# A change to a kernel

A Trainium2 kernel in Tile for eight cores. Each change is traced through the code before it is run; then its result is given, and at the end why.

## The inputs

From the reference program:

~~~python
kernel_name = 'mk_metaformer_d1_conv_nchw512_c7bd1d'
~~~

The reference program's inputs, by name, type and shape, before any split over the cores:

~~~text
x: bfloat16 [8, 512, 32, 32]
L0_conv_Wq: bfloat16 [512, 512]
L0_conv_bq: bfloat16 [512]
L0_conv_Wk: bfloat16 [512, 512]
L0_conv_bk: bfloat16 [512]
L0_conv_Wv: bfloat16 [512, 512]
L0_conv_bv: bfloat16 [512]
L0_conv_Wo: bfloat16 [512, 512]
L0_conv_bo: bfloat16 [512]
L0_ffn_Wa: bfloat16 [3, 160, 160]
L0_ffn_ba: bfloat16 [3, 160]
L0_ffn_Ws: bfloat16 [3, 160, 160]
L0_ffn_bs: bfloat16 [3, 160]
~~~

## The kernel

This version passes the check below.

~~~python
from concourse import bass, mybir
from concourse.kernels.custom_comms.operand import get_peer_info
from concourse.masks import make_identity
F32 = mybir.dt.float32
BF = mybir.dt.bfloat16
FP16 = mybir.dt.float16
I32 = mybir.dt.int32
AF = mybir.ActivationFunctionType
ALU = mybir.AluOpType
AX = mybir.AxisListType
ENG = mybir.EngineType
MAGIC = 12582912.0
RC_LO, RC_HI = 1e-25, 1e28
CORES = ("core_a", "core_b", "hbm")
CT_ORDER = [0, 2, 3, 1]
def input_shard_spec():
    return {"x": (CORES, None, None, None)}
def chip_cores(arm):
    by_rank = {}
    k = int(arm) - int(arm) % 8
    for p in range(8):
        other = type(arm)(k + p, n=512)
        by_rank[other.logical % 8] = other.pa
    return by_rank
def kernel(tc, ins, outs):
    nc = tc.nc
    with (
        tc.sbuf_pool(name="keep", bufs=1) as keep,
        tc.sbuf_pool(name="work", bufs=2) as work,
        tc.psum_pool(name="ps_s", bufs=2) as ps_s,
        tc.psum_pool(name="ps_o", bufs=2) as ps_o,
        tc.psum_pool(name="ps_m", bufs=2) as ps_m,
    ):
        every = [keep.tile([128, 7, 4, 512], BF, name=f"every{p}") for p in range(2)]
        early_cm = tc.sbuf_pool(name="early", bufs=1)
        with tc.collective(
            replica_groups=[list(range(8))], shared_outs=[e[:] for e in every], sems=6
        ) as cc:
            with tc.manual_schedule(engines={ENG.PE}):
                _body(tc, nc, ins, outs, keep, work, ps_s, ps_o, ps_m, every, cc, early_cm)
def _body(tc, nc, ins, outs, keep, work, ps_s, ps_o, ps_m, every, cc, early_cm):
    early = early_cm.__enter__()
    nc.scalar.preload_act_table_set("natural_log_exp_and_others")
    x = keep.tile([128, 4, 1024], BF, name="x")
    xd = ins["x"][0].rearrange("(t p) h w -> p t (h w)", p=128)
    for t in range(4):
        nc.sync.dma_start(out=x[:, t, :], in_=xd[:, t, :])
    wnat = {}
    for n in ("Wq", "Wk", "Wv", "Wo"):
        wnat[n] = (keep if n == "Wo" else early).tile([128, 4, 512], BF, name=f"nat{n}")
        if n == "Wo":
            continue
        nc.sync.dma_start(out=wnat[n][:], in_=ins["L0_conv_" + n][:, :].rearrange("(t p) c -> p t c", p=128))
    bq = keep.tile([128, 4], BF, name="bq")
    nc.gpsimd.dma_start(out=bq[:], in_=ins["L0_conv_bq"].rearrange("(t p) -> p t", p=128))
    brow = keep.tile([1, 2, 512], BF, name="brow")
    nc.gpsimd.dma_start(out=brow[:, 0, :], in_=ins["L0_conv_bv"].rearrange("(o c) -> o c", o=1))
    nc.gpsimd.dma_start(out=brow[:, 1, :], in_=ins["L0_conv_bo"].rearrange("(o c) -> o c", o=1))
    ident = keep.tile([128, 128], BF, name="ident")
    make_identity(nc, ident[:])
    ident16 = keep.tile([128, 128], FP16, name="ident16")
    nc.vector.tensor_copy(ident16[:], ident[:])
    mean_c = keep.tile([128, 1], BF, name="mean_c")
    nc.vector.memset(mean_c[:], 1.0 / 512)
    est_w = keep.tile([128, 128], BF, name="est_w")
    nc.vector.memset(est_w[:], -1.35 * 0.125 / 256)
    ones1 = keep.tile([1, 128], BF, name="ones1")
    nc.vector.memset(ones1[:], 1.0)
    ones_p = keep.tile([128, 1], BF, name="ones_p")
    nc.vector.memset(ones_p[:], 1.0)
    warm_src = keep.tile([128, 512], BF, name="warm_src")
    nc.vector.memset(warm_src[:], 0.0)
    def keep_warm(p, n):
        for i in range(n):
            nc.tensor.matmul(p, lhsT=warm_src[:, 0:128], rhs=warm_src[:], start=True, stop=True)
    def moments(sp, k0, n, veps, eps):
        nc.vector.tensor_tensor(out=veps, in0=sp[:, k0:k0 + n, 0], in1=sp[:, k0:k0 + n, 0], op=ALU.mult)
        nc.vector.tensor_tensor(out=veps, in0=sp[:, k0:k0 + n, 1], in1=veps, op=ALU.subtract)
        nc.vector.tensor_scalar(veps, veps, 0.0, eps, op0=ALU.max, op1=ALU.add)
    def repeat_rows(dst, rows, lo, n, width):
        for i in range(n):
            nc.tensor.matmul(dst[:, i // 4, 128 * (i % 4):128 * (i % 4) + 128],
                             lhsT=ident16[0:width, lo + i:lo + i + 1].to_broadcast([width, 128]), rhs=rows,
                             start=i % 4 == 0, stop=i % 4 == 3, skip_group_check=True)
    warm = ps_m.tile([128, 512], F32, name="warm", tag="m")
    keep_warm(warm[:], 8)
    xsq = early.tile([128, 4, 1024], BF, name="xsq")
    for t in range(4):
        nc.vector.tensor_tensor(out=xsq[:, t, :], in0=x[:, t, :], in1=x[:, t, :], op=ALU.mult)
    xn = keep.tile([128, 4, 1024], FP16, name="xn")
    sp_x = ps_o.tile([128, 8, 2], F32, name="sp_x", tag="o")
    for t in range(4):
        for w, src in enumerate((x, xsq)):
            for k in range(8):
                nc.tensor.matmul(sp_x[:, k, w:w + 1], lhsT=src[:, t, 128 * k:128 * k + 128], rhs=mean_c[:],
                                 start=t == 0 and w == 0 and k == 0, stop=t == 3 and w == 1 and k == 7, skip_group_check=True)
    mv_x = early.tile([128, 8, 2], F32, name="mv_x")
    nc.vector.tensor_copy(mv_x[:], sp_x[:])
    veps_x = early.tile([128, 8], F32, name="veps_x")
    moments(mv_x, 0, 8, veps_x[:], 1e-6)
    mr_x = early.tile([128, 16], FP16, name="mr_x")
    nc.vector.tensor_copy(mr_x[:, 0:8], mv_x[:, :, 0])
    nc.scalar.activation(veps_x[:], veps_x[:], AF.Ln)
    nc.scalar.activation(mr_x[:, 8:16], veps_x[:], AF.Exp, scale=-0.5)
    keep_warm(warm[:], 2)
    rows_ps = ps_o.tile([16, 128], FP16, name="rows_ps", tag="o")
    nc.tensor.transpose(rows_ps[:], mr_x[:], ident16[:])
    rows_x = early.tile([16, 128], FP16, name="rows_x")
    nc.vector.tensor_copy(rows_x[:], rows_ps[:])
    m_ps = ps_s.tile([128, 2, 512], F32, name="m_ps", tag="s")
    r_ps = ps_s.tile([128, 2, 512], F32, name="r_ps", tag="s")
    m16 = early.tile([128, 2, 64, 8], FP16, name="m16")
    r16 = early.tile([128, 2, 64, 8], FP16, name="r16")
    def by_par(ap):
        return ap.rearrange("p (cl par e) -> p par cl e", par=2, e=8)
    def normalize_x(par):
        for dst, src in ((m16, m_ps), (r16, r_ps)):
            nc.scalar.activation(dst[:, par], by_par(src[:].rearrange("p a b -> p (a b)"))[:, par], AF.Copy)
        for t in range(4):
            eng = nc.gpsimd if t == 3 else nc.vector
            xc = early.tile([128, 64, 8], FP16, name="xc", bufs=4)
            eng.tensor_tensor(out=xc[:], in0=by_par(x[:, t, :])[:, par], in1=m16[:, par], op=ALU.subtract)
            eng.tensor_tensor(out=xn[:, t, 512 * par:512 * par + 512].rearrange("p (a b) -> p a b", b=8), in0=xc[:], in1=r16[:, par],
                              op=ALU.mult)
    wT = {n: keep.tile([128, 4, 512], BF, name=f"t{n}") for n in ("Wq", "Wk", "Wv", "Wo")}
    def transpose_w(n, ct, on_act):
        p = ps_m.tile([128, 4, 128], BF, name="p", tag="m")
        for ot in range(4):
            nc.tensor.transpose(p[:, ot, :], wnat[n][:, ot, 128 * ct:128 * ct + 128], ident[:])
        dst = wT[n][:, ct, :].rearrange("p (a b) -> p a b", a=4)
        if on_act:
            nc.scalar.activation(dst, p[:], AF.Copy)
        else:
            nc.vector.tensor_copy(dst, p[:])
    bv_rep = keep.tile([128, 512], F32, name="bv_rep")
    bo_rep = keep.tile([128, 512], F32, name="bo_rep")
    xb = keep.tile([128, 4, 1024], BF, name="xb")
    def bias_rows(i):
        p = ps_m.tile([128, 512], F32, name="p", tag="m")
        nc.tensor.matmul(p[:], lhsT=ones1[:], rhs=brow[:, i, :], start=True, stop=True)
        nc.scalar.activation((bv_rep, bo_rep)[i][:], p[:], AF.Copy)
        if i == 1:
            for t in range(4):
                for n in range(2):
                    nc.gpsimd.tensor_tensor(out=xb[:, t, 512 * n:512 * n + 512], in0=x[:, t, 512 * n:512 * n + 512],
                                            in1=bo_rep[:], op=ALU.add)
    qT = [keep.tile([128, 2048], FP16, name=f"qT{par}") for par in range(2)]
    kT = keep.tile([128, 4096], FP16, name="kT")
    v = keep.tile([128, 8, 8, 65], BF, name="v")
    nc.gpsimd.memset(v[:, :, :, 64:65], 1.0)
    def project_q(hp, par, on_act=False):
        p = ps_m.tile([128, 512], F32, name="p", tag="m")
        for t in range(4):
            nc.tensor.matmul(p[:], lhsT=wT["Wq"][:, t, 128 * hp:128 * hp + 128], rhs=xn[:, t, 512 * par:512 * par + 512],
                             start=t == 0, stop=t == 3)
        src = p[:].rearrange("p (cl a j) -> p cl a j", a=2, j=4)
        dst = qT[par][:, 512 * hp:512 * hp + 512].rearrange("p (a cl j) -> p cl a j", a=2, j=4)
        if on_act:
            nc.scalar.activation(dst, src, AF.Identity, bias=bq[:, hp:hp + 1])
        else:
            nc.vector.tensor_scalar(dst, src, bq[:, hp:hp + 1], None, op0=ALU.add)
    def project_k(hp, n, on_act=False):
        p = ps_m.tile([128, 512], F32, name="p", tag="m")
        for t in range(4):
            nc.tensor.matmul(p[:], lhsT=wT["Wk"][:, t, 128 * hp:128 * hp + 128], rhs=xn[:, t, 512 * n:512 * n + 512],
                             start=t == 0, stop=t == 3)
        if on_act:
            nc.scalar.activation(kT[:, 1024 * hp + 512 * n:1024 * hp + 512 * n + 512], p[:], AF.Copy)
        else:
            nc.vector.tensor_copy(kT[:, 1024 * hp + 512 * n:1024 * hp + 512 * n + 512], p[:])
    def project_v(kt):
        p = ps_m.tile([128, 512], F32, name="p", tag="m")
        for t in range(4):
            nc.tensor.matmul(p[:], lhsT=xn[:, t, 128 * kt:128 * kt + 128], rhs=wT["Wv"][:, t, :], start=t == 0, stop=t == 3)
        nc.vector.tensor_tensor(out=v[:, kt, :, 0:64], in0=p[:].rearrange("p (h d) -> p h d", h=8),
                                in1=bv_rep[:].rearrange("p (h d) -> p h d", h=8), op=ALU.add)
    shift = [keep.tile([128, 1], F32, name=f"shift{h}") for h in range(4)]
    rm = [keep.tile([128, 2], BF, name=f"rm{h}") for h in range(4)]
    def estimate_a(hp):
        for h in range(2):
            rows = slice(64 * h, 64 * h + 64)
            p = ps_m.tile([128, 128], F32, name="p", tag="m")
            nc.tensor.matmul(p[:], lhsT=qT[0][rows, 512 * hp:512 * hp + 512:4], rhs=kT[rows, 1024 * hp:1024 * hp + 512:4],
                             start=True, stop=True)
            nc.vector.tensor_reduce(rm[hp][:, h:h + 1], p[:], axis=AX.X, op=ALU.max)
    def estimate_b(hp):
        p2 = ps_m.tile([128, 1], F32, name="p2", tag="m")
        for h in range(2):
            nc.tensor.matmul(p2[:], lhsT=est_w[:], rhs=rm[hp][:, h:h + 1], start=h == 0, stop=h == 1)
        nc.vector.tensor_copy(shift[hp][:], p2[:])
    oT = [keep.tile([128, 2048], BF, name=f"oT{par}") for par in range(2)]
    rc_all = keep.tile([128, 8, 8], F32, name="rc_all")
    on_of = {}
    def normalize(par, hp, h, o):
        if h == 0:
            on_of[par, hp] = work.tile([128, 2, 2, 2, 64], BF, name="on")
        on = on_of[par, hp]
        ov = o[:, 0:260].rearrange("p (t e) -> p t e", e=65)
        rc = rc_all[:, 4 * par + hp, 4 * h:4 * h + 4]
        nc.vector.reciprocal(rc, ov[:, :, 64])
        nc.vector.tensor_tensor(
            out=on[:, h].rearrange("p c j d -> p j c d"),
            in0=ov[:, :, 0:64].rearrange("p (j c) d -> p j c d", j=2),
            in1=rc.rearrange("p (j c) -> p j c", j=2).unsqueeze(3).to_broadcast([128, 2, 2, 64]),
            op=ALU.mult)
    def transpose_o(par, hp):
        on = on_of[par, hp]
        p = ps_m.tile([128, 4, 128], BF, name="p", tag="m")
        for h in range(2):
            for c in range(2):
                nc.tensor.transpose(p[:, 2 * h + c, :], on[:, h, c].rearrange("p j d -> p (j d)"), ident[:])
        nc.vector.tensor_copy(oT[par][:, 512 * hp:512 * hp + 512], p[:].rearrange("p a b -> p (a b)"))
    def scores(par, hp, kt):
        s = ps_s.tile([128, 2, 512], F32, name="s", tag="s")
        for h in range(2):
            nc.tensor.matmul(s[:, h, :], lhsT=kT[64 * h:64 * h + 64, 1024 * hp + 128 * kt:1024 * hp + 128 * kt + 128],
                             rhs=qT[par][64 * h:64 * h + 64, 512 * hp:512 * hp + 512], start=True, stop=True)
        pt = work.tile([128, 2, 512], BF, name="pt", bufs=4)
        nc.scalar.activation(pt[:], s[:], AF.Exp, bias=shift[hp][:], scale=0.125)
        return pt
    def values(o, hp, h, kt, pt):
        for t in range(4):
            nc.tensor.matmul(o[:, 65 * t:65 * t + 65], lhsT=pt[:, h, 128 * t:128 * t + 128],
                             rhs=v[:, kt, 2 * hp + h, :], start=kt == 0 and t == 0, stop=kt == 7 and t == 3,
                             skip_group_check=True)
    def attention(groups, fillers, before):
        pts = {}
        o = {}
        for i in range(len(groups) + 1):
            for f in before.get(i, ()):
                f()
            if i < len(groups):
                par, hp, kt = groups[i]
                pts[i] = [scores(par, hp, kt), scores(par, hp, kt + 1)]
            fill = list(fillers.get(i, ()))
            half = len(fill) // 2 if i < len(groups) else 0
            for f in fill[:half]:
                f()
            if i > 0:
                par, hp, kt = groups[i - 1]
                for h in range(2):
                    if kt == 0:
                        o[h] = ps_o.tile([128, 512], F32, name="o", tag="o")
                    for d in range(2):
                        values(o[h], hp, h, kt + d, pts[i - 1][d])
                    if kt == 6:
                        normalize(par, hp, h, o[h])
            for f in fill[half:]:
                f()
    flag = [keep.tile([1, 1], I32, name=f"flag{par}") for par in range(2)]
    def check_sums(par):
        rcs = rc_all[:, 4 * par:4 * par + 4, :]
        inside = work.tile([128, 4, 8], F32, name="inside")
        nc.vector.tensor_scalar(inside[:], rcs, RC_LO, RC_HI, op0=ALU.max, op1=ALU.min)
        nc.vector.tensor_tensor(out=inside[:], in0=inside[:], in1=rcs, op=ALU.is_equal)
        low = work.tile([128, 1], BF, name="low")
        nc.vector.tensor_reduce(low[:], inside[:].rearrange("p a b -> p (a b)"), axis=AX.X, op=ALU.min)
        n_ok = ps_m.tile([1, 1], F32, name="n_ok", tag="m")
        nc.tensor.matmul(n_ok[:], lhsT=low[:], rhs=ones_p[:], start=True, stop=True)
        nc.vector.tensor_scalar(flag[par][:], n_ok[:], 127.5, None, op0=ALU.is_lt)
    def attention_by_row_max(par, scratch, scratch2):
        pr, ptx = scratch[:, 0:2, :], scratch[:, 2:4, :].rearrange("p a (b c) -> p (a b) c", c=128)
        ks, qs = scratch2[:, 0:2, :].bitcast(FP16), scratch2[:, 2, 0:256].bitcast(FP16)
        vf = v[:].rearrange("p k h e -> p k (h e)")
        s = ps_s.tile([128, 2, 512], F32, name="s", tag="s")
        with tc.For_i(0, 4, 1) as hp, tc.For_i(0, 2, 1) as c:
            on = work.tile([128, 2, 2, 64], BF, name="onx", bufs=1)
            nc.vector.tensor_copy(ks, kT[:, bass.ds(hp * 1024, 1024)].rearrange("p (a b) -> p a b", a=2))
            for a in range(2):
                nc.vector.tensor_copy(qs[:, 128 * a:128 * a + 128], qT[par][:, bass.ds(hp * 512 + c * 128 + 256 * a, 128)])
            for h in range(2):
                rows = slice(64 * h, 64 * h + 64)
                for a in range(2):
                    for n in range(2):
                        nc.tensor.matmul(s[:, n, :], lhsT=qs[rows, 128 * a:128 * a + 128], rhs=ks[rows, n, :],
                                         start=True, stop=True)
                    top = work.tile([128, 1], F32, name="top")
                    nc.vector.tensor_reduce(top[:], s[:].rearrange("p a b -> p (a b)"), axis=AX.X, op=ALU.max)
                    nc.vector.tensor_scalar(top[:], top[:], -0.125, None, op0=ALU.mult)
                    nc.scalar.activation(pr, s[:], AF.Exp, bias=top[:], scale=0.125)
                    p = ps_m.tile([128, 8, 128], BF, name="p", tag="m")
                    for kt in range(8):
                        nc.tensor.transpose(p[:, kt, :], pr[:, kt // 4, 128 * (kt % 4):128 * (kt % 4) + 128], ident[:])
                    nc.vector.tensor_copy(ptx, p[:])
                    o = ps_m.tile([128, 65], F32, name="o", tag="m")
                    for kt in range(8):
                        nc.tensor.matmul(o[:], lhsT=ptx[:, kt, :], rhs=vf[:, kt, bass.ds(hp * 130 + 65 * h, 65)],
                                         start=kt == 0, stop=kt == 7)
                    rc = work.tile([128, 1], F32, name="rc")
                    nc.vector.reciprocal(rc[:], o[:, 64:65])
                    nc.vector.tensor_scalar(on[:, h, a, :], o[:, 0:64], rc[:], None, op0=ALU.mult)
            p = ps_m.tile([128, 2, 128], BF, name="p", tag="m")
            for h in range(2):
                nc.tensor.transpose(p[:, h, :], on[:, h].rearrange("p a d -> p (a d)"), ident[:])
                nc.vector.tensor_copy(oT[par][:, bass.ds(hp * 512 + c * 128 + 256 * h, 128)], p[:, h, :])
    nat1 = keep.tile([128, 3, 128], BF, name="nat1")
    nat2 = keep.tile([128, 3, 384], BF, name="nat2")
    nat3 = keep.tile([4, 384], BF, name="nat3")
    w1T = keep.tile([128, 3, 128], BF, name="w1T")
    w2T = keep.tile([128, 3, 3, 128], BF, name="w2T")
    w3T = keep.tile([128, 3, 4], BF, name="w3T")
    for tl in (nat1, nat2, nat3):
        nc.gpsimd.memset(tl[:], 0.0)
    for i, (wn, bn) in enumerate((("Wa", "ba"), ("Ws", "bs"))):
        w, b = ins["L0_ffn_" + wn], ins["L0_ffn_" + bn]
        col = lambda l, lo, hi: b[l, lo:hi].rearrange("(p o) -> p o", o=1)
        r = 256 + 32 * i
        q = nc.sync
        q.dma_start(out=nat1[:, i, 0:37], in_=w[0, 0:128, 0:37])
        q.dma_start(out=nat1[:, i, 37:38], in_=col(0, 0, 128))
        q.dma_start(out=nat1[32 * i:32 * i + 32, 2, 0:37], in_=w[0, 128:160, 0:37])
        q.dma_start(out=nat1[32 * i:32 * i + 32, 2, 37:38], in_=col(0, 128, 160))
        q.dma_start(out=nat2[:, i, 128 * i:128 * i + 128], in_=w[1, 0:128, 0:128])
        q.dma_start(out=nat2[:, i, r:r + 32], in_=w[1, 0:128, 128:160])
        q.dma_start(out=nat2[:, i, 320:321], in_=col(1, 0, 128))
        q.dma_start(out=nat2[32 * i:32 * i + 32, 2, 128 * i:128 * i + 128], in_=w[1, 128:160, 0:128])
        q.dma_start(out=nat2[32 * i:32 * i + 32, 2, r:r + 32], in_=w[1, 128:160, 128:160])
        q.dma_start(out=nat2[32 * i:32 * i + 32, 2, 320:321], in_=col(1, 128, 160))
        q.dma_start(out=nat3[2 * i:2 * i + 2, 128 * i:128 * i + 128], in_=w[2, 100:102, 0:128])
        q.dma_start(out=nat3[2 * i:2 * i + 2, r:r + 32], in_=w[2, 100:102, 128:160])
        q.dma_start(out=nat3[2 * i:2 * i + 2, 320:321], in_=col(2, 100, 102))
    nc.gpsimd.memset(nat1[64:65, 2, 37:38], 1.0)
    nc.gpsimd.memset(nat2[64:65, 2, 320:321], 1.0)
    for t in range(4):
        for a in range(2):
            nc.sync.dma_start(out=wnat["Wo"][:, t, :].rearrange("p (j a d) -> p j a d", a=2, j=4)[:, :, a],
                              in_=ins["L0_conv_Wo"][128 * t:128 * t + 128, 256 * a:256 * a + 256].rearrange("p (j d) -> p j d", j=4))
    for i in range(3):
        nc.gpsimd.tensor_copy(nat1[:, i, 64:102], nat1[:, i, 0:38])
    def ffn_weights(u):
        p = ps_m.tile([128, 3, 128], BF, name="p", tag="m")
        if u == 0:
            for i in range(3):
                nc.tensor.transpose(p[:, i, :], nat1[:, i, :], ident[:])
            nc.vector.tensor_copy(w1T[:], p[:])
        elif u < 4:
            for ot in range(3):
                nc.tensor.transpose(p[:, ot, :], nat2[:, ot, 128 * (u - 1):128 * u], ident[:])
            nc.vector.tensor_copy(w2T[:, u - 1], p[:])
        else:
            for i in range(3):
                nc.tensor.transpose(p[:, i, 0:4], nat3[:, 128 * i:128 * i + 128], ident[0:4, 0:4])
            nc.vector.tensor_copy(w3T[:], p[:, :, 0:4])
    pw = keep.tile([128, 4, 16], BF, name="pw")
    iota = keep.tile([128, 16], F32, name="iota")
    for i in range(16):
        nc.gpsimd.memset(pw[:, :, i:i + 1], 16.0 - i)
        nc.gpsimd.memset(iota[:, i:i + 1], MAGIC + i)
    def project_out(par, hp):
        p = ps_m.tile([128, 512], F32, name="p", tag="m")
        for j in range(4):
            nc.tensor.matmul(p[:], lhsT=oT[par][:, 512 * hp + j:512 * hp + 512:4], rhs=wT["Wo"][:, j, :],
                             start=j == 0, stop=j == 3)
        nc.vector.tensor_tensor(out=tt[par][:, hp, :], in0=p[:], in1=xb[:, hp, 512 * par:512 * par + 512], op=ALU.add)
        eng = nc.vector if par == 1 and hp == 3 else nc.gpsimd
        eng.tensor_tensor(out=tsq[par][:, hp, :], in0=tt[par][:, hp, :], in1=tt[par][:, hp, :], op=ALU.mult)
    st = {}
    def small_psum(par, shape, dt, name):
        if par == 1:
            return ps_o.tile(shape, dt, name=name, tag="o")
        return ps_m.tile(shape, dt, name=name, tag="m")
    def first_tile(par):
        p = ps_m.tile([128, 4, 128], BF, name="p", tag="m")
        for k in range(4):
            nc.tensor.transpose(p[:, k, :], tt[par][:, 0, 128 * k:128 * k + 128], ident[:])
        nc.vector.tensor_copy(tT[par][:], p[:])
    def token_stats(par, hps):
        if ("sp", par) not in st:
            if par == 1:
                st["sp", par] = ps_s.tile([128, 4, 2], F32, name="sp", tag="s")
            else:
                st["sp", par] = ps_m.tile([128, 4, 2], F32, name="sp", tag="m")
        sp = st["sp", par]
        for hp in hps:
            for w, src in enumerate((tt[par], tsq[par])):
                for k in range(4):
                    nc.tensor.matmul(sp[:, k, w:w + 1], lhsT=src[:, hp, 128 * k:128 * k + 128], rhs=mean_c[:],
                                     start=hp == 0 and w == 0 and k == 0, stop=hp == 3 and w == 1 and k == 3, skip_group_check=True)
    def token_norm(par):
        mv = late.tile([128, 4, 2], F32, name="mv")
        nc.vector.tensor_copy(mv[:], st["sp", par][:])
        veps = late.tile([128, 4], F32, name="veps")
        moments(mv, 0, 4, veps[:], 1e-5)
        rs = late.tile([128, 4], F32, name="rs")
        nc.scalar.activation(rs[:], veps[:], AF.Ln)
        nc.scalar.activation(rs[:], rs[:], AF.Exp, scale=-0.5)
        th = late.tile([128, 4], F32, name="th")
        nc.vector.tensor_tensor(out=th[:], in0=veps[:], in1=rs[:], op=ALU.mult)
        nc.vector.scalar_tensor_tensor(out=th[:], in0=th[:], scalar=0.5, in1=mv[:, :, 0], op0=ALU.mult, op1=ALU.add)
        rw = late.tile([128, 8], FP16, name="rw")
        nc.vector.tensor_scalar(rw[:, 0:4], rs[:], 1.0, None, op0=ALU.add)
        mr = late.tile([128, 4], F32, name="mrt")
        nc.vector.tensor_tensor(out=mr[:], in0=mv[:, :, 0], in1=rs[:], op=ALU.mult)
        nc.vector.tensor_scalar(rw[:, 4:8], mr[:], -60000.0, 60000.0, op0=ALU.max, op1=ALU.min)
        st["mv"], st["rs"], st["th"], st["rw"] = mv, rs, th, rw
    def features(par):
        mv, rs, th, t0 = st["mv"], st["rs"], st["th"], tT[par]
        wt = late.tile([128, 4, 64], BF, name="wt")
        for k in range(4):
            nc.vector.scalar_tensor_tensor(out=wt[:, k, :], in0=t0[:, k, 16:80], scalar=th[:, k:k + 1],
                                           in1=pw[:].rearrange("p g i -> p (g i)"), op0=ALU.is_gt, op1=ALU.mult)
        top = late.tile([128, 4, 4], F32, name="top4")
        nc.vector.tensor_reduce(top[:].rearrange("p k (s b) -> p k b s", b=2),
                                wt[:].rearrange("p k (b s i) -> p k b s i", b=2, i=16), axis=AX.X, op=ALU.max)
        nib = late.tile([128, 4, 4], F32, name="nib")
        nc.vector.tensor_scalar(nib[:], top[:], -1.0, 16.0, op0=ALU.mult, op1=ALU.add)
        fv = st["feat", par][:].rearrange("p k (s c) -> p k s c", s=2)
        fks = st["feat", par][:].rearrange("p k (s c) -> p (k s) c", s=2)
        pairs = "p k (s b) -> p (k s) b"
        nc.vector.scalar_tensor_tensor(out=fks[:, :, 0:2], in0=top[:].rearrange(pairs, b=2), scalar=0.0,
                                       in1=nib[:].rearrange(pairs, b=2), op0=ALU.is_gt, op1=ALU.mult)
        xv = late.tile([128, 4, 2], F32, name="xv")
        nc.vector.tensor_tensor(out=xv[:], in0=t0[:, :, 105:107], in1=mv[:, :, 0:1].to_broadcast([128, 4, 2]), op=ALU.subtract)
        nc.vector.tensor_tensor(out=fv[:, :, :, 35:37], in0=xv[:].unsqueeze(2).to_broadcast([128, 4, 2, 2]),
                                in1=rs[:].unsqueeze(2).unsqueeze(3).to_broadcast([128, 4, 2, 2]), op=ALU.mult)
    def empty_features(par):
        feat = late.tile([128, 4, 128], BF, name="feat", bufs=1)
        nc.gpsimd.memset(feat[:], 0.0)
        nc.gpsimd.memset(feat[:, :, 37:38], 1.0)
        nc.gpsimd.memset(feat[:, :, 101:102], 1.0)
        st["feat", par] = feat
    def norm_rows(par):
        p = small_psum(par, [8, 128], FP16, "p")
        nc.tensor.transpose(p[:], st["rw"][:], ident16[:])
        rows = late.tile([8, 128], FP16, name="rows")
        nc.scalar.activation(rows[:], p[:], AF.Copy)
        r1 = late.tile([128, 512], FP16, name="r1")
        mr = late.tile([128, 512], FP16, name="mr2")
        for i, dst in enumerate((r1, mr)):
            pb = ps_m.tile([128, 1, 512], F32, name="pb", tag="m")
            repeat_rows(pb, rows[:], 4 * i, 4, 8)
            nc.scalar.activation(dst[:], pb[:, 0, :], AF.Copy)
        st["r1"], st["mr"] = r1, mr
    def results(par):
        r1, mr = st["r1"], st["mr"]
        for slot, ct in enumerate(CT_ORDER):
            eng = nc.gpsimd if slot == 3 else nc.vector
            c2 = late.tile([128, 512], BF, name="c2", bufs=2)
            eng.tensor_tensor(out=c2[:], in0=tt[par][:, ct, :], in1=r1[:], op=ALU.mult)
            eng.tensor_tensor(out=fin[par][:, slot, :], in0=c2[:], in1=mr[:], op=ALU.subtract)
    def hidden(par):
        feat = st["feat", par]
        pT = small_psum(par, [128, 4, 128], BF, "pT")
        for k in range(4):
            nc.tensor.transpose(pT[:, k, :], feat[:, k, :], ident[:])
        fT = late.tile([128, 512], BF, name="fT")
        nc.vector.tensor_copy(fT[:].rearrange("p (a b) -> p a b", a=4), pT[:])
        f = late.tile([128, 4, 3], F32, name="f")
        nc.vector.tensor_tensor(out=f[:], in0=tT[par][:, :, 0:3], in1=st["th"][:].unsqueeze(2).to_broadcast([128, 4, 3]), op=ALU.is_gt)
        msk = late.tile([128, 4, 2], F32, name="msk")
        tmp = late.tile([128, 4], F32, name="tmp")
        nc.vector.tensor_tensor(out=msk[:, :, 0], in0=f[:, :, 0], in1=f[:, :, 1], op=ALU.mult)
        nc.vector.tensor_tensor(out=tmp[:], in0=f[:, :, 0], in1=msk[:, :, 0], op=ALU.subtract)
        nc.vector.tensor_tensor(out=msk[:, :, 1], in0=tmp[:], in1=f[:, :, 2], op=ALU.mult)
        act1 = late.tile([128, 4], F32, name="act1")
        nc.vector.tensor_tensor(out=act1[:], in0=msk[:, :, 0], in1=msk[:, :, 1], op=ALU.add)
        act2 = late.tile([128, 4], F32, name="act2")
        nc.vector.tensor_scalar(act2[:], act1[:], 2.0, None, op0=ALU.mult)
        yield
        h1 = late.tile([128, 3, 2, 512], BF, name="h1")
        h2 = late.tile([128, 3, 2, 512], BF, name="h2")
        def relu(dst, src, k):
            if k % 2 == 0:
                nc.scalar.activation(dst, src, AF.Relu)
            else:
                nc.vector.tensor_scalar(dst, src, 0.0, None, op0=ALU.max)
        def hid_psum(s):
            if par == 1 and s == 1:
                return ps_o.tile([128, 512], F32, name="ph", tag="o")[:]
            return ps_m.tile([128, 512], F32, name="ph", tag="m")[:]
        for o in range(3):
            ph = [hid_psum(s) for s in range(2)]
            for s in range(2):
                nc.tensor.matmul(ph[s], lhsT=w1T[64 * s:64 * s + 64, o, :], rhs=fT[64 * s:64 * s + 64, :], start=True, stop=True)
            for s in range(2):
                relu(h1[:, o, s, :], ph[s], s)
            yield
        for o in range(3):
            dts = [(0, 2), (1, 2), (0, 1, 2)][o]
            for s in range(2):
                ph = hid_psum(s)
                for d in dts:
                    nc.tensor.matmul(ph, lhsT=w2T[:, d, o, :], rhs=h1[:, d, s, :], start=d == dts[0], stop=d == dts[-1])
                relu(h2[:, o, s, :], ph, s)
                yield
        py = small_psum(par, [128, 4, 2, 4], F32, "py")
        for k in range(4):
            for s in range(2):
                for d in range(3):
                    nc.tensor.matmul(py[:, k, s, :], lhsT=h2[:, d, s, 128 * k:128 * k + 128], rhs=w3T[:, d, :],
                                     start=k == 0 and s == 0 and d == 0, stop=k == 3 and s == 1 and d == 2, skip_group_check=True)
        ya = late.tile([128, 2, 4, 2, 2], F32, name="ya")
        for n in range(2):
            nc.vector.tensor_tensor(out=ya[:, n], in0=py[:, :, :, 2 * n:2 * n + 2],
                                    in1=msk[:, :, n].unsqueeze(2).unsqueeze(3).to_broadcast([128, 4, 2, 2]), op=ALU.mult)
        y = late.tile([128, 4, 2, 2], F32, name="y")
        nc.vector.tensor_tensor(out=y[:], in0=ya[:, 0], in1=ya[:, 1], op=ALU.add)
        rr = late.tile([128, 4, 2], F32, name="rr")
        nc.vector.tensor_scalar(rr[:], y[:, :, :, 0], 0.0, 15.0, op0=ALU.max, op1=ALU.min)
        rm_ = late.tile([128, 4, 2], F32, name="rm_")
        nc.vector.tensor_scalar(rm_[:], rr[:], MAGIC, None, op0=ALU.add)
        oh = late.tile([128, 4, 33], BF, name="oh")
        eq = late.tile([128, 4, 2, 16], F32, name="eq")
        nc.vector.tensor_tensor(out=eq[:], in0=rm_[:].unsqueeze(3).to_broadcast([128, 4, 2, 16]),
                                in1=iota[:].unsqueeze(1).unsqueeze(1).to_broadcast([128, 4, 2, 16]), op=ALU.is_equal)
        nc.vector.tensor_tensor(out=oh[:, :, 0:32], in0=eq[:].rearrange("p k s i -> p k (s i)"),
                                in1=act2[:].unsqueeze(2).to_broadcast([128, 4, 32]), op=ALU.mult)
        nc.vector.scalar_tensor_tensor(out=oh[:, :, 32], in0=y[:, :, 1, 1], scalar=0.5, in1=act1[:], op0=ALU.is_gt, op1=ALU.mult)
        yield
        pO = small_psum(par, [33, 4, 128], BF, "pO")
        for k in range(4):
            nc.tensor.transpose(pO[:, k, :], oh[:, k, :], ident[:])
        f1 = fin[par][0:33, 3, :]
        nc.vector.tensor_tensor(out=f1, in0=pO[:].rearrange("p a b -> p (a b)"), in1=f1, op=ALU.add)
    out_d = outs[0].rearrange("b (t p) h w -> p b t (h w)", p=128)
    PIECES = [[(0, 2, 0, 128)], [(2, 3, 0, 128), (3, 4, 33, 128)], [(3, 4, 0, 33)]]
    def send(par, parts):
        for arm in tc.SwitchCoreId([ENG.Pool, ENG.SP]):
            r = arm.logical % 8
            cores = chip_cores(arm)
            if r == 0 and par == 0 and 0 in parts:
                cc.wait_entry_barrier(synchronizes=[e[:] for e in every])
            for part in parts:
                sem = cc.sems[3 * par + part]
                if r != 0:
                    info = get_peer_info(arm.pa, cores[0])
                    for lo, hi, p0, p1 in PIECES[part]:
                        cc.remote_dma(every[par][p0:p1, r - 1, lo:hi, :], fin[par][p0:p1, lo:hi, :], remote_sem=sem,
                                      pid=info.peer_pid, routing_id=info.peer_routing_id, dma_engine_mask=info.peer_dma_mask)
                    continue
                cols = slice(512 * par, 512 * par + 512)
                for lo, hi, p0, p1 in PIECES[part]:
                    for slot in range(lo, hi):
                        nc.sync.dma_start(out=out_d[p0:p1, 0, CT_ORDER[slot], cols], in_=fin[par][p0:p1, slot, :])
                n_sem = sum(bin(get_peer_info(cores[q], arm.pa).peer_dma_mask).count("1") for q in range(1, 8))
                cc.wait_inc(sem, n_sem * len(PIECES[part]), acquire=[every[par][p0:p1, :, lo:hi, :] for lo, hi, p0, p1 in PIECES[part]])
                for lo, hi, p0, p1 in PIECES[part]:
                    for slot in range(lo, hi):
                        nc.sync.dma_start(out=out_d[p0:p1, 1:8, CT_ORDER[slot], cols], in_=every[par][p0:p1, :, slot, :])
    def later(f, *args):
        return lambda: f(*args)
    def add(i, *f):
        fillers[i].append(later(*f))
    def mend(par):
        again = nc.values_load(flag[par][:], min_val=0, max_val=1)
        with tc.If(again == 1):
            attention_by_row_max(par, tsq[1], tt[1])
            if par == 1:
                for hp in range(4):
                    project_out(1, hp)
                first_tile(1)
                token_stats(1, range(4))
    repeat_rows(m_ps, rows_x[:], 0, 8, 16)
    repeat_rows(r_ps, rows_x[:], 8, 8, 16)
    normalize_x(0)
    for ct in range(4):
        transpose_w("Wq", ct, ct > 1)
    for ct in range(4):
        transpose_w("Wk", ct, True)
    keep_warm(warm[:], 2)
    project_k(0, 0, True)
    project_q(0, 0, True)
    normalize_x(1)
    bias_rows(0)
    for ct in range(4):
        transpose_w("Wv", ct, True)
    estimate_a(0)
    project_v(0)
    estimate_b(0)
    project_v(1)
    early_cm.__exit__(None, None, None)
    late_cm = tc.sbuf_pool(name="late", bufs=1, reuse_waits="tile")
    late = late_cm.__enter__()
    tt = [late.tile([128, 4, 512], BF, name=f"t{par}") for par in range(2)]
    tsq = [late.tile([128, 4, 512], BF, name=f"tsq{par}") for par in range(2)]
    fin = [late.tile([128, 4, 512], BF, name=f"fin{par}") for par in range(2)]
    tT = [late.tile([128, 4, 128], BF, name=f"tT{par}") for par in range(2)]
    groups = [(par, hp, kt) for par in range(2) for hp in range(4) for kt in range(0, 8, 2)]
    fillers = {i: [] for i in range(len(groups) + 1)}
    add(0, project_v, 2)
    add(0, project_v, 3)
    add(0, project_k, 0, 1)
    add(1, project_v, 4)
    add(1, project_v, 5)
    add(2, project_v, 6)
    add(2, project_v, 7)
    add(2, project_q, 1, 0)
    add(3, project_k, 1, 0)
    add(3, estimate_a, 1)
    add(3, estimate_b, 1)
    add(4, project_k, 1, 1)
    add(4, bias_rows, 1)
    for hp in (2, 3):
        g = 4 * hp - 4
        add(g + 1, project_q, hp, 0)
        add(g + 2, project_k, hp, 0)
        add(g + 3, estimate_a, hp)
        add(g + 3, estimate_b, hp)
        add(g + 4, project_k, hp, 1)
    add(13, project_q, 0, 1)
    for j in range(4):
        add(11 + j, transpose_w, "Wo", j, False)
    for u in range(5):
        add(13 + u // 2, ffn_weights, u)
    for par in range(2):
        for hp in range(4):
            g = 16 * par + 4 * hp + 5
            if g <= len(groups):
                fillers[g].insert(0, later(transpose_o, par, hp))
    add(17, check_sums, 0)
    before = {18: [later(mend, 0)]}
    add(17, project_q, 1, 1)
    add(18, project_out, 0, 0)
    add(18, project_out, 0, 1)
    add(19, project_out, 0, 2)
    add(19, project_out, 0, 3)
    add(20, first_tile, 0)
    add(20, empty_features, 0)
    add(20, token_stats, 0, range(4))
    add(20, token_norm, 0)
    add(20, project_q, 2, 1)
    add(21, features, 0)
    add(21, norm_rows, 0)
    add(21, results, 0)
    hid0 = hidden(0)
    step0 = lambda: next(hid0, None)
    for g in (22, 23, 24, 24, 25, 25, 26, 27, 27, 28, 29, 30):
        add(g, step0)
    add(22, project_out, 1, 0)
    add(23, project_q, 3, 1)
    add(24, send, 0, (0, 1))
    add(26, project_out, 1, 1)
    add(28, first_tile, 1)
    add(30, empty_features, 1)
    add(30, project_out, 1, 2)
    add(31, send, 0, (2,))
    add(32, token_stats, 1, range(3))
    attention(groups, fillers, before)
    transpose_o(1, 3)
    project_out(1, 3)
    check_sums(1)
    token_stats(1, (3,))
    mend(1)
    token_norm(1)
    features(1)
    norm_rows(1)
    results(1)
    for _ in hidden(1):
        pass
    send(1, (0, 1, 2))
    late_cm.__exit__(None, None, None)
~~~

## The check

Each version is built for the chip and then run in the instruction-level simulator with its race detector on. The run must end, and the outputs must be finite and agree with the reference within bounds. A version can fail by a data race, a semaphore race, a deadlock, NaN or inf, wrong values, a read of memory that it has not written, or a refusal by the build. The simulator fills memory that was never written with NaN and refuses most reads of bytes that still belong to an earlier tile. Tile gives a tile its slot at its first write; tiles of one tag take their slots in the order in which the code first writes them, while other ready work may be reordered; a deadlock over slots is found when the kernel is built.

## Change 1, to the kernel above

~~~diff
--- before.py
+++ after.py
@@ -68,6 +68,19 @@
     nc.vector.memset(ones1[:], 1.0)
     ones_p = keep.tile([128, 1], BF, name="ones_p")
     nc.vector.memset(ones_p[:], 1.0)
+    wT = {n: keep.tile([128, 4, 512], BF, name=f"t{n}") for n in ("Wq", "Wk", "Wv", "Wo")}
+    def transpose_w(n, ct, on_act):
+        if n != "Wo" and ct % 2 == 1:
+            p = ps_o.tile([128, 4, 128], BF, name="p", tag="o")
+        else:
+            p = ps_m.tile([128, 4, 128], BF, name="p", tag="m")
+        for ot in range(4):
+            nc.tensor.transpose(p[:, ot, :], wnat[n][:, ot, 128 * ct:128 * ct + 128], ident[:])
+        dst = wT[n][:, ct, :].rearrange("p (a b) -> p a b", a=4)
+        if on_act:
+            nc.scalar.activation(dst, p[:], AF.Copy)
+        else:
+            nc.vector.tensor_copy(dst, p[:])
     warm_src = keep.tile([128, 512], BF, name="warm_src")
     nc.vector.memset(warm_src[:], 0.0)
     def keep_warm(p, n):
@@ -82,8 +95,9 @@
             nc.tensor.matmul(dst[:, i // 4, 128 * (i % 4):128 * (i % 4) + 128],
                              lhsT=ident16[0:width, lo + i:lo + i + 1].to_broadcast([width, 128]), rhs=rows,
                              start=i % 4 == 0, stop=i % 4 == 3, skip_group_check=True)
-    warm = ps_m.tile([128, 512], F32, name="warm", tag="m")
-    keep_warm(warm[:], 8)
+    m_ps = ps_s.tile([128, 2, 512], F32, name="m_ps", tag="s")
+    r_ps = ps_s.tile([128, 2, 512], F32, name="r_ps", tag="s")
+    keep_warm(r_ps[:, 0, :], 6)
     xsq = early.tile([128, 4, 1024], BF, name="xsq")
     for t in range(4):
         nc.vector.tensor_tensor(out=xsq[:, t, :], in0=x[:, t, :], in1=x[:, t, :], op=ALU.mult)
@@ -94,6 +108,8 @@
             for k in range(8):
                 nc.tensor.matmul(sp_x[:, k, w:w + 1], lhsT=src[:, t, 128 * k:128 * k + 128], rhs=mean_c[:],
                                  start=t == 0 and w == 0 and k == 0, stop=t == 3 and w == 1 and k == 7, skip_group_check=True)
+        if t < 3:
+            keep_warm(r_ps[:, 0, :], 2)
     mv_x = early.tile([128, 8, 2], F32, name="mv_x")
     nc.vector.tensor_copy(mv_x[:], sp_x[:])
     veps_x = early.tile([128, 8], F32, name="veps_x")
@@ -102,13 +118,12 @@
     nc.vector.tensor_copy(mr_x[:, 0:8], mv_x[:, :, 0])
     nc.scalar.activation(veps_x[:], veps_x[:], AF.Ln)
     nc.scalar.activation(mr_x[:, 8:16], veps_x[:], AF.Exp, scale=-0.5)
-    keep_warm(warm[:], 2)
+    for ct in range(2):
+        transpose_w("Wq", ct, False)
     rows_ps = ps_o.tile([16, 128], FP16, name="rows_ps", tag="o")
     nc.tensor.transpose(rows_ps[:], mr_x[:], ident16[:])
     rows_x = early.tile([16, 128], FP16, name="rows_x")
     nc.vector.tensor_copy(rows_x[:], rows_ps[:])
-    m_ps = ps_s.tile([128, 2, 512], F32, name="m_ps", tag="s")
-    r_ps = ps_s.tile([128, 2, 512], F32, name="r_ps", tag="s")
     m16 = early.tile([128, 2, 64, 8], FP16, name="m16")
     r16 = early.tile([128, 2, 64, 8], FP16, name="r16")
     def by_par(ap):
@@ -122,16 +137,6 @@
             eng.tensor_tensor(out=xc[:], in0=by_par(x[:, t, :])[:, par], in1=m16[:, par], op=ALU.subtract)
             eng.tensor_tensor(out=xn[:, t, 512 * par:512 * par + 512].rearrange("p (a b) -> p a b", b=8), in0=xc[:], in1=r16[:, par],
                               op=ALU.mult)
-    wT = {n: keep.tile([128, 4, 512], BF, name=f"t{n}") for n in ("Wq", "Wk", "Wv", "Wo")}
-    def transpose_w(n, ct, on_act):
-        p = ps_m.tile([128, 4, 128], BF, name="p", tag="m")
-        for ot in range(4):
-            nc.tensor.transpose(p[:, ot, :], wnat[n][:, ot, 128 * ct:128 * ct + 128], ident[:])
-        dst = wT[n][:, ct, :].rearrange("p (a b) -> p a b", a=4)
-        if on_act:
-            nc.scalar.activation(dst, p[:], AF.Copy)
-        else:
-            nc.vector.tensor_copy(dst, p[:])
     bv_rep = keep.tile([128, 512], F32, name="bv_rep")
     bo_rep = keep.tile([128, 512], F32, name="bo_rep")
     xb = keep.tile([128, 4, 1024], BF, name="xb")
@@ -260,20 +265,18 @@
         nc.vector.tensor_scalar(flag[par][:], n_ok[:], 127.5, None, op0=ALU.is_lt)
     def attention_by_row_max(par, scratch, scratch2):
         pr, ptx = scratch[:, 0:2, :], scratch[:, 2:4, :].rearrange("p a (b c) -> p (a b) c", c=128)
-        ks, qs = scratch2[:, 0:2, :].bitcast(FP16), scratch2[:, 2, 0:256].bitcast(FP16)
+        ks, qs = scratch2[:, 0:2, :].bitcast(FP16), scratch2[:, 2, 0:128].bitcast(FP16)
         vf = v[:].rearrange("p k h e -> p k (h e)")
         s = ps_s.tile([128, 2, 512], F32, name="s", tag="s")
         with tc.For_i(0, 4, 1) as hp, tc.For_i(0, 2, 1) as c:
-            on = work.tile([128, 2, 2, 64], BF, name="onx", bufs=1)
+            on = work.tile([128, 2, 128], BF, name="onx", bufs=1)
             nc.vector.tensor_copy(ks, kT[:, bass.ds(hp * 1024, 1024)].rearrange("p (a b) -> p a b", a=2))
-            for a in range(2):
-                nc.vector.tensor_copy(qs[:, 128 * a:128 * a + 128], qT[par][:, bass.ds(hp * 512 + c * 128 + 256 * a, 128)])
-            for h in range(2):
-                rows = slice(64 * h, 64 * h + 64)
-                for a in range(2):
+            with tc.For_i(0, 2, 1) as a:
+                nc.vector.tensor_copy(qs, qT[par][:, bass.ds(hp * 512 + c * 128 + a * 256, 128)])
+                for h in range(2):
+                    rows = slice(64 * h, 64 * h + 64)
                     for n in range(2):
-                        nc.tensor.matmul(s[:, n, :], lhsT=qs[rows, 128 * a:128 * a + 128], rhs=ks[rows, n, :],
-                                         start=True, stop=True)
+                        nc.tensor.matmul(s[:, n, :], lhsT=qs[rows, :], rhs=ks[rows, n, :], start=True, stop=True)
                     top = work.tile([128, 1], F32, name="top")
                     nc.vector.tensor_reduce(top[:], s[:].rearrange("p a b -> p (a b)"), axis=AX.X, op=ALU.max)
                     nc.vector.tensor_scalar(top[:], top[:], -0.125, None, op0=ALU.mult)
@@ -288,10 +291,10 @@
                                          start=kt == 0, stop=kt == 7)
                     rc = work.tile([128, 1], F32, name="rc")
                     nc.vector.reciprocal(rc[:], o[:, 64:65])
-                    nc.vector.tensor_scalar(on[:, h, a, :], o[:, 0:64], rc[:], None, op0=ALU.mult)
+                    nc.vector.tensor_scalar(on[:, h, bass.ds(a * 64, 64)], o[:, 0:64], rc[:], None, op0=ALU.mult)
             p = ps_m.tile([128, 2, 128], BF, name="p", tag="m")
             for h in range(2):
-                nc.tensor.transpose(p[:, h, :], on[:, h].rearrange("p a d -> p (a d)"), ident[:])
+                nc.tensor.transpose(p[:, h, :], on[:, h, :], ident[:])
                 nc.vector.tensor_copy(oT[par][:, bass.ds(hp * 512 + c * 128 + 256 * h, 128)], p[:, h, :])
     nat1 = keep.tile([128, 3, 128], BF, name="nat1")
     nat2 = keep.tile([128, 3, 384], BF, name="nat2")
@@ -325,8 +328,9 @@
         for a in range(2):
             nc.sync.dma_start(out=wnat["Wo"][:, t, :].rearrange("p (j a d) -> p j a d", a=2, j=4)[:, :, a],
                               in_=ins["L0_conv_Wo"][128 * t:128 * t + 128, 256 * a:256 * a + 256].rearrange("p (j d) -> p j d", j=4))
-    for i in range(3):
-        nc.gpsimd.tensor_copy(nat1[:, i, 64:102], nat1[:, i, 0:38])
+    def double_nat1():
+        for i in range(3):
+            nc.gpsimd.tensor_copy(nat1[:, i, 64:102], nat1[:, i, 0:38])
     def ffn_weights(u):
         p = ps_m.tile([128, 3, 128], BF, name="p", tag="m")
         if u == 0:
@@ -552,18 +556,18 @@
                 token_stats(1, range(4))
     repeat_rows(m_ps, rows_x[:], 0, 8, 16)
     repeat_rows(r_ps, rows_x[:], 8, 8, 16)
+    for ct in range(2, 4):
+        transpose_w("Wq", ct, True)
     normalize_x(0)
     for ct in range(4):
-        transpose_w("Wq", ct, ct > 1)
+        transpose_w("Wk", ct, True)
     for ct in range(4):
-        transpose_w("Wk", ct, True)
-    keep_warm(warm[:], 2)
+        transpose_w("Wv", ct, True)
+    keep_warm(r_ps[:, 1, :], 2)
     project_k(0, 0, True)
-    project_q(0, 0, True)
+    project_q(0, 0, False)
     normalize_x(1)
     bias_rows(0)
-    for ct in range(4):
-        transpose_w("Wv", ct, True)
     estimate_a(0)
     project_v(0)
     estimate_b(0)
@@ -590,6 +594,7 @@
     add(3, estimate_b, 1)
     add(4, project_k, 1, 1)
     add(4, bias_rows, 1)
+    add(6, double_nat1)
     for hp in (2, 3):
         g = 4 * hp - 4
         add(g + 1, project_q, hp, 0)
@@ -636,16 +641,24 @@
     add(31, send, 0, (2,))
     add(32, token_stats, 1, range(3))
     attention(groups, fillers, before)
+    idle = ps_s.tile([128, 512], F32, name="idle", tag="s")
     transpose_o(1, 3)
+    keep_warm(idle[:], 2)
     project_out(1, 3)
     check_sums(1)
+    keep_warm(idle[:], 3)
     token_stats(1, (3,))
     mend(1)
+    keep_warm(idle[:], 6)
     token_norm(1)
     features(1)
     norm_rows(1)
+    keep_warm(idle[:], 3)
     results(1)
-    for _ in hidden(1):
+    hid1 = hidden(1)
+    next(hid1)
+    keep_warm(idle[:], 2)
+    for _ in hid1:
         pass
     send(1, (0, 1, 2))
     late_cm.__exit__(None, None, None)
~~~

### Trace

1. The diff, hunk by hunk.
 - `transpose_w` and `wT` move up. Odd `ct` of Wq/Wk/Wv now use pool `ps_o`, tag "o"; the others keep `ps_m`, tag "m".
 - `m_ps` and `r_ps` (tag "s") move up. The tile `warm` goes away, and `keep_warm` writes `r_ps[:, 0, :]`, also between the `sp_x` trips.
 - Wq ct 0 and 1 are transposed before `rows_ps`.
 - `attention_by_row_max`: `a` becomes a dynamic loop, `qs` shrinks to 128 columns, `on` becomes [128, 2, 128].
 - The doubling of `nat1` becomes `double_nat1`, filler 6.
 - Start sequence: Wq 2, 3, then `normalize_x(0)`, Wk, Wv, `keep_warm(r_ps[:, 1, :], 2)`; `project_q(0, 0, False)`.
 - Tail: a new tile `idle` of tag "s", warmed at six places; `hidden(1)` is stepped once before the rest.

2. Do the moved definitions have their names? `transpose_w` uses `wnat`, `ident`, `ps_o` and `ps_m`, all made above it. `wnat` for Wq, Wk and Wv is written by DMAs before any call, and all these transposes precede `early_cm.__exit__`. The Wo transposes come at fillers 11 to 14, after the Wo DMAs. This closes on those lines.

3. Do the "o" tiles fit two slots at the start? First writes in order: `sp_x`, p of Wq ct 1, `rows_ps`, p of Wq ct 3, then odd Wk and Wv. `sp_x` is last read by `nc.vector.tensor_copy(mv_x[:], sp_x[:])`, which needs no later PE work. Wq ct 1 is released by a Vector copy; `rows_ps` takes the slot of `sp_x`. Each later p is released by its own copy. No cycle.

4. Does early warming spoil the repeated rows? The first six matmuls and the three pairs write zeros into bank 0 of `r_ps`. Later `repeat_rows(r_ps, ...)` writes columns 128·(i%4) with `start=i % 4 == 0`, so i=0 clears the bank's bits, and i=0..3 cover all 512 columns; i=4..7 do bank 1. The Trainium skill (PSUM) states that clear bits make a matmul overwrite. Both banks hold the reciprocal rows afterwards, and the sums in `sp_x` lie in another bank.

5. What does the later `keep_warm(r_ps[:, 1, :], 2)` overwrite? `keep_warm` multiplies `warm_src`, memset to 0.0, so all 512 columns of bank 1 become zero. `normalize_x(0)` has read by then; `normalize_x(1)` comes after `project_q(0, 0, False)`. It reads `by_par(...)[:, 1]`: column 16·cl + 8 + e for cl 0..63. For cl 0 that is 8..15 (bank 0), for cl 31 504..511, for cl 32 520..527 (bank 1), for cl 63 1016..1023. Tile orders the read after the zero write, so it is no race, but `r16[:, 1, 32:64]` becomes 0.

6. The effect: `xn[:, t, 768:1024]` is xc·0 = 0 for 256 tokens. Their keys are zero, their values are only `bv_rep`, their queries only `bq`. These are finite, wrong intermediates. How far the outputs move against the bounds cannot be had from the code, but the arithmetic is wrong in any run that starts.

7. Does the fallback still compute the same? `scratch2[:, 2, 0:128].bitcast(FP16)` has 128 two-byte columns, matching the copied `bass.ds(..., 128)`. `on[:, h, bass.ds(a * 64, 64)]` covers columns 0..63 for a=0 and 64..127 for a=1 before the transpose reads 128. The order of `h` and `a` changes, the set of pairs does not. Indices close.

8. `double_nat1` at filler 6: who reads columns 64:102 first? `ffn_weights(0)`, filler 13, later in code. The memset and DMAs into `nat1` come before. The copy is SBUF to SBUF on GpSimd. It closes.

9. Tail: which tiles hold the two slots of tag "s"? PSUM is full: `ps_s` 2×2 banks, `ps_o` 2, `ps_m` 2, total 8, so tag "s" has exactly two slots.
 - The score tiles of group 31 release through their Exp activations.
 - At filler 32, `token_stats(1, range(3))` first writes `st["sp", 1]`, `ps_s.tile(..., tag="s")`. Its last read is in `token_norm(1)`, after `mend(1)`. One slot is held.
 - `keep_warm(idle[:], 2)` after `transpose_o(1, 3)` first writes `idle`. It is written again after `check_sums(1)`, after `mend(1)`, after `norm_rows(1)` and after the first step of `hid1`. The second slot is held past `mend(1)`.

10. What does `mend(1)` need? It traces `attention_by_row_max(1, ...)`, with `s = ps_s.tile([128, 2, 512], F32, name="s", tag="s")`, first written by the score matmuls in its loops. That is a third live tile. Before the change only `sp` was live there, so two slots sufficed.

11. Can either holder let go sooner? A release depends on all accessors of a tile. `sp` is written inside the conditional by `token_stats(1, range(4))` and read by `token_norm` after it. `idle` is accessed by `keep_warm(idle[:], 6)`, a PE instruction after the conditional; `tc.manual_schedule(engines={ENG.PE})` keeps PE in code order, so it cannot move before the fallback's matmuls. Hence `s` waits for the release of `idle` or `sp`, and both wait for instructions behind `s`. The condition being false at run time does not help, since the slot is settled at build time.

12. Is `mend(0)` caught likewise? Before group 18, the score tiles of group 17 release through Exp, `sp` of par 0 is in `ps_m`, and `idle` does not exist yet. It closes.

13. Weighing: two faults stand. The zeroed bank of `r_ps` would give wrong numbers at run time. The three live tiles on two "s" slots around `mend(1)` form a cycle on every schedule and are met while the kernel is built, before any value exists. The forecast is a slot deadlock at build.

Verdict before the run: it deadlocks (chance of passing: 3 in 100).

### Result

The version deadlocked.

~~~text
concourse.bass_interp.DeadlockException: Deadlock detected!
Tile s_4829 (needed by I-4828, BassTileConditionalBlock from kernel.py::550) is waiting for a slot of tag 's' (without tag= or offset=, a tile's tag is its name) of pool 'ps_s' (bufs=2); all of that tag's slots are held by idle_4779, sp_4754.
If the tiles on a line above must be live at the same time, raise bufs= for their tag or give some of them another tag.
Core 0, ins I-4996, InstMatmult from kernel.py::88 deadlocked waiting for instruction I-4828, BassTileConditionalBlock from kernel.py::550 to start in instruction I-4996
Core 0, ins I-4997, InstMatmult from kernel.py::88 deadlocked waiting for instruction I-4996, InstMatmult from kernel.py::88 to start in instruction I-4997
Core 0, ins I-4998, InstMatmult from kernel.py::88 deadlocked waiting for instruction I-4997, InstMatmult from kernel.py::88 to start in instruction I-4998
Core 0, ins I-5003, InstTensorCopy from kernel.py::385 deadlocked waiting for instruction I-4992, InstMatmult from kernel.py::381 to complete in instruction I-5003
Core 0, ins I-5003, InstTensorCopy from kernel.py::385 deadlocked waiting for instruction I-4989, InstMatmult from kernel.py::381 to complete in instruction I-5003
Core 0, ins I-5003, InstTensorCopy from kernel.py::385 deadlocked waiting for instruction I-4991, InstMatmul
~~~

## Trying a fix

Steps 9 to 11 found it: s_4829, needed by conditional I-4828, lacks a slot while idle_4779 and sp_4754 hold both. Warming after `mend(1)` needs a fresh tile. Step 5's zeroed bank also stands; that warming needs a tile outside `r_ps`.

~~~diff
--- before.py
+++ after.py
@@ -564,5 +564,6 @@
     for ct in range(4):
         transpose_w("Wv", ct, True)
-    keep_warm(r_ps[:, 1, :], 2)
+    warm = ps_m.tile([128, 512], F32, name="warm", tag="m")
+    keep_warm(warm[:], 2)
     project_k(0, 0, True)
     project_q(0, 0, False)
@@ -650,4 +651,5 @@
     token_stats(1, (3,))
     mend(1)
+    idle = ps_s.tile([128, 512], F32, name="idle2", tag="s")
     keep_warm(idle[:], 6)
     token_norm(1)
~~~

The first `idle` now ends before `mend(1)`, so `s` takes its slot beside `sp`; `idle2` follows once `s` is released. `warm` has no later use and frees its "m" slot before the projections need it, while `r_ps` keeps its rows for `normalize_x(1)`. No pool grows. The remaining risk is the reshaped fallback, where `on` is first written inside the new inner loop and read after it; `mend(0)` builds the same shape, which makes a refusal unlikely. Chance of passing: 87 in 100.

The patched version passed the check.

The run confirms the patched version as a whole under the check; it was not run on a chip. The patch cures the slot cycle, and by the code it also cures the zeroed bank, though no run tested either hunk alone. All warming calls stay; of the change only the removal of the tile `warm` is taken back, for the two warming matmuls before `project_k(0, 0, True)`. The printed code shows no other place to mend.

## Why change 1 failed

Tile frees a slot only after all accessors of its tile, the ones behind a conditional included. This is a Tile rule, and the message shows it at work. Before the change only `sp` was live across `mend(1)`, so `s` had the second slot of tag "s"; the change let `idle` hold that slot across `mend(1)` too.

The second fault follows another rule: a read returns the last write before it in program order, and ordering the two does not bring back what that write replaced. The old code warmed its own tile `warm`, never `r_ps`, so the rows lasted until `normalize_x(1)`.

On a chip. The build stops while the instructions are being ordered, so no program exists and nothing reaches a chip.

The trace in hindsight. The forecast was right, by the right cause. Steps 9 to 11 decided it. One detail is false: step 1 says that `idle` is warmed at six places, but the diff has five `keep_warm(idle[:], ...)` calls, the five that step 9 lists; nothing in the forecast rests on that count. Step 12's clearance of `mend(0)` is consistent with the message, which names only tiles of the tail, and with the patched version, which leaves `mend(0)` as it was and passes. The zeroed bank of steps 5 and 6 never ran, since the build stopped first. The patched version warms a separate tile there, so its pass does not show whether the zeros alone would have broken the bounds.

To carry over. When a change adds a long-lived tile to a tag, go through the first writes of that tag's tiles, those inside conditional blocks included. At each one, count the new tile and the earlier tiles of the tag that still have an access behind it in an order that cannot change, and compare with `bufs`: a count above it deadlocks, while a count within it does not by itself clear a conditional block.
